# Lift factors computed on GpSimd and broadcast through DRAM; first-tile SiLU output buffer and related waits reworked

A Trainium2 kernel in raw Bass, reviewed for correctness before it was run.

## The reference

~~~python
import numpy as np
import jax
import jax.numpy as jnp
def _softmax(x, axis=-1):
    return jax.nn.softmax(x, axis=axis)
def _gelu(x):
    return jax.nn.gelu(x, approximate=True)
def _silu(x):
    return jax.nn.silu(x)
def _sigmoid(x):
    return jax.nn.sigmoid(x)
def _layernorm(x, axis=-1, eps=1e-05):
    m = jnp.mean(x, axis=axis, keepdims=True)
    v = jnp.var(x, axis=axis, keepdims=True)
    return (x - m) / jnp.sqrt(v + eps)
def _scatter_add(tgt, idx, src, axis=0):
    return tgt.at[idx].add(src)
def _segment_sum(src, seg, n):
    return jax.ops.segment_sum(src, seg, n)
kernel_name = 'mk_xattn_ffn_d1_seqx_r4_45d182'
def setup_inputs(seed: int=0):
    np.random.seed(seed)
    _w = jnp.asarray
    def _rec_inputs():
        import jax
        import jax.numpy as jnp
        _rk = jax.random.key(seed)
        x = 2.818e-05 + 1 * jax.random.normal(jax.random.fold_in(_rk, 1), (32, 128, 256), jnp.float32)
        _lenS = 128 - jax.random.randint(jax.random.fold_in(_rk, 7), (32,), 0, max(1, 128 // 4) + 1, jnp.int32)
        _lenS2 = 128 - jax.random.randint(jax.random.fold_in(_rk, 8), (32,), 0, max(1, 128 // 4) + 1, jnp.int32)
        _ctx_2048P = jax.random.normal(jax.random.fold_in(_rk, 11), (32, 16, 512), jnp.float32)
        _ctx_2048c = jax.random.dirichlet(jax.random.fold_in(_rk, 511), 0.3 * jnp.ones((16,), jnp.float32), (32, 128))
        _ctx_2048t = jnp.einsum('bsk,bkd->bsd', _ctx_2048c, _ctx_2048P)
        _ctx_2048t = _ctx_2048t * jax.lax.rsqrt(jnp.mean(jnp.square(_ctx_2048t)) + 1e-12) * 0.953939
        ctx_2048 = -0.000125008 + 0.999885 * (_ctx_2048t + 0.3 * jax.random.normal(jax.random.fold_in(_rk, 611), (32, 128, 512), jnp.float32))
        _validS = jnp.arange(128)[None, :] < _lenS[:, None]
        _validS2 = jnp.arange(128)[None, :] < _lenS2[:, None]
        _causal = jnp.tril(jnp.ones((128, 128), dtype=bool))
        mask_BxS2_fk1 = jnp.where(jnp.broadcast_to(_validS2[:, :], (32, 128)), 1.0, 0.0).astype(jnp.float32)
        return (x, ctx_2048, mask_BxS2_fk1)
    x, ctx_2048, mask_BxS2_fk1 = _rec_inputs()
    def _L0_xattn_setup():
        import jax, jax.numpy as jnp
        import numpy as np
        B, S, T = (32, 128, 128)
        SRC_SIZE, TGT_SIZE, OUT_SIZE, NUM_HEAD = (512, 256, 256, 8)
        HEAD_DIM = OUT_SIZE // NUM_HEAD
        key = jax.random.key(seed)
        ks = jax.random.split(key, 12)
        src = jax.random.normal(ks[0], (B, S, SRC_SIZE), dtype=jnp.float32)
        tgt = jax.random.normal(ks[1], (B, T, TGT_SIZE), dtype=jnp.float32)
        src_mask = (jax.random.uniform(ks[2], (B, S)) > 0.3).astype(jnp.float32)
        src_mask = src_mask.at[:, 0].set(1.0)
        tgt_mask = (jax.random.uniform(ks[3], (B, T)) > 0.3).astype(jnp.float32)
        tgt_mask = tgt_mask.at[:, 0].set(1.0)
        def lin(k, out_f, in_f):
            return jax.random.normal(k, (out_f, in_f), dtype=jnp.float32) / np.sqrt(in_f)
        W_src = lin(ks[4], 2 * OUT_SIZE, SRC_SIZE)
        b_src = jnp.zeros((2 * OUT_SIZE,), jnp.float32)
        W_tgt = lin(ks[5], OUT_SIZE, TGT_SIZE)
        b_tgt = jnp.zeros((OUT_SIZE,), jnp.float32)
        W_out = lin(ks[6], OUT_SIZE, OUT_SIZE + TGT_SIZE)
        b_out = jnp.zeros((OUT_SIZE,), jnp.float32)
        return {'src': src, 'tgt': tgt, 'src_mask': src_mask, 'tgt_mask': tgt_mask, 'W_src': W_src, 'b_src': b_src, 'W_tgt': W_tgt, 'b_tgt': b_tgt, 'W_out': W_out, 'b_out': b_out}
    _L0_xattn_all = _L0_xattn_setup()
    _L0_xattn_in = {k: v for k, v in _L0_xattn_all.items() if k in ('W_src', 'b_src', 'W_tgt', 'b_tgt', 'W_out', 'b_out')}
    del _L0_xattn_all
    def _L0_ffn_setup():
        import jax, jax.numpy as jnp
        import numpy as np
        D_IN, D_HID = (256, 1024)
        def _ternary(key, shape):
            return jax.random.randint(key, shape, -1, 2).astype(jnp.float32)
        def _tlin(x, w, s):
            return jnp.einsum('bsi,oi->bso', x, w) * s
        key = jax.random.key(seed)
        ks = jax.random.split(key, 12)
        inv = lambda fan: 1.0 / np.sqrt(fan).astype(np.float32)
        return {'x': jax.random.normal(ks[0], (4, 512, D_IN), dtype=jnp.float32), 'w1_w': _ternary(ks[1], (D_HID, D_IN)), 'w1_s': jax.random.uniform(ks[2], (D_HID,), dtype=jnp.float32) * inv(D_IN), 'w2_w': _ternary(ks[3], (D_HID, D_IN)), 'w2_s': jax.random.uniform(ks[4], (D_HID,), dtype=jnp.float32) * inv(D_IN), 'h1_w': _ternary(ks[5], (D_HID, D_HID)), 'h1_s': jax.random.uniform(ks[6], (D_HID,), dtype=jnp.float32) * inv(D_HID), 'h2_w': _ternary(ks[7], (D_HID, D_HID)), 'h2_s': jax.random.uniform(ks[8], (D_HID,), dtype=jnp.float32) * inv(D_HID), 'w3_w': _ternary(ks[9], (D_IN, D_HID)), 'w3_s': jax.random.uniform(ks[10], (D_IN,), dtype=jnp.float32) * inv(D_HID)}
    _L0_ffn_all = _L0_ffn_setup()
    _L0_ffn_in = {k: v for k, v in _L0_ffn_all.items() if k in ('w1_w', 'w1_s', 'w2_w', 'w2_s', 'h1_w', 'h1_s', 'h2_w', 'h2_s', 'w3_w', 'w3_s')}
    del _L0_ffn_all
    return {'x': x, 'ctx_2048': ctx_2048, 'mask_BxS2_fk1': mask_BxS2_fk1, 'L0_xattn_W_src': _L0_xattn_in['W_src'], 'L0_xattn_b_src': _L0_xattn_in['b_src'], 'L0_xattn_W_tgt': _L0_xattn_in['W_tgt'], 'L0_xattn_b_tgt': _L0_xattn_in['b_tgt'], 'L0_xattn_W_out': _L0_xattn_in['W_out'], 'L0_xattn_b_out': _L0_xattn_in['b_out'], 'L0_ffn_w1_w': _L0_ffn_in['w1_w'], 'L0_ffn_w1_s': _L0_ffn_in['w1_s'], 'L0_ffn_w2_w': _L0_ffn_in['w2_w'], 'L0_ffn_w2_s': _L0_ffn_in['w2_s'], 'L0_ffn_h1_w': _L0_ffn_in['h1_w'], 'L0_ffn_h1_s': _L0_ffn_in['h1_s'], 'L0_ffn_h2_w': _L0_ffn_in['h2_w'], 'L0_ffn_h2_s': _L0_ffn_in['h2_s'], 'L0_ffn_w3_w': _L0_ffn_in['w3_w'], 'L0_ffn_w3_s': _L0_ffn_in['w3_s']}
def reference(x, ctx_2048, mask_BxS2_fk1, L0_xattn_W_src, L0_xattn_b_src, L0_xattn_W_tgt, L0_xattn_b_tgt, L0_xattn_W_out, L0_xattn_b_out, L0_ffn_w1_w, L0_ffn_w1_s, L0_ffn_w2_w, L0_ffn_w2_s, L0_ffn_h1_w, L0_ffn_h1_s, L0_ffn_h2_w, L0_ffn_h2_s, L0_ffn_w3_w, L0_ffn_w3_s):
    import jax
    import jax.numpy as jnp
    def _L0_xattn_ref(src, tgt, src_mask, tgt_mask, W_src, b_src, W_tgt, b_tgt, W_out, b_out):
        import jax, jax.numpy as jnp
        import numpy as np
        B, S, T = (32, 128, 128)
        SRC_SIZE, TGT_SIZE, OUT_SIZE, NUM_HEAD = (512, 256, 256, 8)
        HEAD_DIM = OUT_SIZE // NUM_HEAD
        b, s, _ = src.shape
        t = tgt.shape[1]
        src_trans = jnp.einsum('bsf,of->bso', src, W_src) + b_src
        tgt_trans = jnp.einsum('btf,of->bto', tgt, W_tgt) + b_tgt
        src_trans = src_trans * src_mask[:, :, None]
        tgt_trans = tgt_trans * tgt_mask[:, :, None]
        src_key, src_val = jnp.split(src_trans, 2, axis=2)
        k = src_key.reshape(b, s, NUM_HEAD, HEAD_DIM)
        v = src_val.reshape(b, s, NUM_HEAD, HEAD_DIM)
        q = tgt_trans.reshape(b, t, NUM_HEAD, HEAD_DIM)
        scores = jnp.einsum('bthd,bshd->bhts', q, k) / np.sqrt(HEAD_DIM)
        scores = jnp.where(src_mask[:, None, None, :] == 0, -jnp.inf, scores)
        attn = jax.nn.softmax(scores, axis=-1)
        tgt_update = jnp.einsum('bhts,bshd->bthd', attn, v).reshape(b, t, OUT_SIZE)
        cat_tgt = jnp.concatenate([tgt, tgt_update], axis=2)
        return jnp.einsum('btf,of->bto', cat_tgt, W_out) + b_out
    def _L0_ffn_ref(x, w1_w, w1_s, w2_w, w2_s, h1_w, h1_s, h2_w, h2_s, w3_w, w3_s):
        import jax, jax.numpy as jnp
        import numpy as np
        D_IN, D_HID = (256, 1024)
        def _ternary(key, shape):
            return jax.random.randint(key, shape, -1, 2).astype(jnp.float32)
        def _tlin(x, w, s):
            return jnp.einsum('bsi,oi->bso', x, w) * s
        h = jax.nn.silu(_tlin(x, w1_w, w1_s)) * _tlin(x, w2_w, w2_s)
        h = jax.nn.gelu(_tlin(h, h1_w, h1_s), approximate=False)
        h = jax.nn.gelu(_tlin(h, h2_w, h2_s), approximate=False)
        return _tlin(h, w3_w, w3_s)
    x = x + _L0_xattn_ref(ctx_2048, _layernorm(x, axis=-1), mask_BxS2_fk1, mask_BxS2_fk1, L0_xattn_W_src, L0_xattn_b_src, L0_xattn_W_tgt, L0_xattn_b_tgt, L0_xattn_W_out, L0_xattn_b_out)
    x = x + _L0_ffn_ref(_layernorm(x, axis=-1), L0_ffn_w1_w, L0_ffn_w1_s, L0_ffn_w2_w, L0_ffn_w2_s, L0_ffn_h1_w, L0_ffn_h1_s, L0_ffn_h2_w, L0_ffn_h2_s, L0_ffn_w3_w, L0_ffn_w3_s)
    return x
_drawn_inputs = setup_inputs
def setup_inputs(seed=0):
    import zlib
    import numpy as np
    out = dict(_drawn_inputs(seed))
    spreads = {'L0_xattn_b_src': (0.0, 0.1), 'L0_xattn_b_tgt': (0.0, 0.1), 'L0_xattn_b_out': (0.0, 0.1)}
    factors = {}
    for name, (base, spread) in spreads.items():
        noise = np.random.default_rng([zlib.crc32(name.encode()), seed]).standard_normal(out[name].shape)
        drawn = base * np.exp(spread * noise) if base else spread * noise
        out[name] = jnp.asarray(drawn.astype(out[name].dtype))
    for name, factor in factors.items():
        out[name] = (out[name] * factor).astype(out[name].dtype)
    return out
~~~

## The kernel before

This version passed the check below.

Parts that the change does not touch are left out, as marked.

~~~python
import numpy as np
import concourse.bass as bass
from concourse import mybir
from contextlib import ExitStack
F32, F32R, I32 = mybir.dt.float32, mybir.dt.float32r, mybir.dt.int32
U16, BF16, F16 = mybir.dt.uint16, mybir.dt.bfloat16, mybir.dt.float16
ALU, ACT, AX = mybir.AluOpType, mybir.ActivationFunctionType, mybir.AxisListType
P = 128
B, D, DC, HID = 32, 256, 512, 1024
HEADS, DH = 8, 32
NB = 2
T = NB * P
TILES = B // NB
KD, KC, KH = D // P, DC // P, HID // P
ROWS = P // DH
SCALE = 1.0 / float(np.sqrt(DH))
EPS = 1e-5
LIFT = 2.0 ** 22
ROOM = 2.0 ** 26
BOUNDED = 2 * KD + KH
CH = 1024
CHUNKS = 2 * KD + 2 * KH + KH * D // CH
EARLY = 2 * KD
WARM = 8
PAD = 8
MASKED = -3.0e38
PER = dict(
# ... lines 28 to 37 left out
def program(nc, x, ctxT, mask_row, mask_col, wsT, wvT, wtT, woT, first_rows, second_rows, x_mask_1, w1T, w2T, h1T, h2T,
            w3T, out):
    st = ExitStack()
    with st:
        def sb(name, shape, dt=F32):
            return st.enter_context(nc.sbuf_tensor(name, shape, dt))
# ... lines 44 to 52 left out
        WK, WV = sb("WK", [P, KC, D]), sb("WV", [P, KC, D])
        WQ, WO = sb("WQ", [P, KD, D]), sb("WO", [P, 2 * KD, D])
        NC = 2 * KD + NB + 4 * KH
# ... lines 56 to 78 left out
        pr = [sb(f"pr{j}", [P, ROWS, KD, P]) for j in range(NB)]
        mx, nmx, den, rden = (sb(n, [P, NB, HEADS]) for n in ("mx", "nmx", "den", "rden"))
        pb = [sb(f"pb{j}", [P, ROWS, HEADS * DH]) for j in range(NB)]
        upd = sb("upd", [P, NB, KD, P])
        p_dram = [nc.dram_tensor(f"p_dram{j}", (ROWS, P, HEADS * DH), F32, kind="Internal").ap() for j in range(NB)]
        pT = [pr[j][:].rearrange("p r c s -> p (r c s)").rearrange("p (t h b) -> p t h b", t=ROWS, h=HEADS)
              for j in range(NB)]
        x_dram = nc.dram_tensor("x_dram", (ROWS, P, KD * NB * DH), F32, kind="Internal").ap()
        x2_dram = nc.dram_tensor("x2_dram", (ROWS, P, KD * NB * DH), F32, kind="Internal").ap()
        sizes_dram = nc.dram_tensor("sizes_dram", (P, 6), F32, kind="Internal").ap()
        all_sizes = pb[0][:].rearrange("p s n -> p (s n)")[:, 0:6 * P]
        def turned(buf):
            return buf[:].rearrange("p c t -> p (c t)").rearrange("p (a c j i) -> p a c j i", a=ROWS, c=KD, j=NB)
        x1, res, xn2 = sb("x1", [P, NB, D]), sb("res", [P, NB, D]), sb("xn2", [P, NB, D])
        sb("pad", [P, PAD])
        x2h, x2l = sb("x2h", [P, KD, T], F32R), sb("x2l", [P, KD, T], F32R)
        hAh = sb("hAh", [P, KH, T], F32R)
        hAl, gA = with_raw("hAl", KH, T)
        hBh, tile1_home = with_raw("hBh", KH, T)
        hBl, gB = with_raw("hBl", KH, T)
# ... lines 99 to 120 left out
        F = [st.enter_context(nc.psum_tensor(f"F{i}", [P, 2, T], F32)) for i in range(2)]
        G = [st.enter_context(nc.psum_tensor(f"G{i}", [P, 2 * T], F32)) for i in range(2)]
        S = st.enter_context(nc.psum_tensor("S", [P, ROWS, NB, KD, P], F32))
# ... lines 124 to 144 left out
        def mid_bank(f, q):
            if q in (6, 10) and isinstance(f, int) and (f == TILES - 1 or f in (0, TILES - 2) and q == 6):
                return G[0][:].rearrange("p (h t) -> p h t", h=2)
            return F[q % 2][:]
        def is_first(f):
            return isinstance(f, int) and f == 0
        def g_pair(f, q):
            if q >= 8 or is_first(f):
                return g[:, q % 2]
            return (gA, gB)[q // 4][:, 2 * (q % 4):2 * (q % 4) + 2, :]
        def sem(name):
            return st.enter_context(nc.semaphore(name))
        x_loaded = sem("x_loaded")
        x_loaded_1 = sem("x_loaded_1")
        ctx_loaded = sem("ctx_loaded")
        ctx_loaded_1 = sem("ctx_loaded_1")
        mrow_loaded = sem("mrow_loaded")
        mcol_loaded = sem("mcol_loaded")
        xn_ready = sem("xn_ready")
        xt_ready = sem("xt_ready")
# ... lines 165 to 212 left out
        xn2_ready = sem("xn2_ready")
        x2t_done = sem("x2t_done")
        x2hi_ready = sem("x2hi_ready")
        x2_ready = sem("x2_ready")
        x2f_ready = sem("x2f_ready")
        gscols_ready = sem("gscols_ready")
        squares_ready = sem("squares_ready")
        sizes_ready = sem("sizes_ready")
        scales_squared = sem("scales_squared")
        sizes_written = sem("sizes_written")
        sizes_loaded = sem("sizes_loaded")
        whole_ready = sem("whole_ready")
        inverse_roots = sem("inverse_roots")
        lift_steps = sem("lift_steps")
        lifted_cols_ready = sem("lifted_cols_ready")
        in_lift = sem("in_lift")
        gate_done = sem("gate_done")
        up_done = sem("up_done")
        sil_ready = sem("sil_ready")
        g_ready = sem("g_ready")
        mid_done = sem("mid_done")
        gelu_ready = sem("gelu_ready")
# ... lines 235 to 258 left out
        stats_seen = sem("stats_seen")
        def at(name, tile, k):
            value = tile * PER[name] + k
            return max(value, 0) if isinstance(value, int) else value
# ... lines 263 to 294 left out
        def _(sp):
# ... lines 296 to 298 left out
            def load_mask_row(m):
# ... lines 300 to 302 left out
                sp.wait_ge(mask_bias_ready, at("mask_bias_ready", last, 1))
                sp.dma_start(mrow, mask_row[bass.ds(m, 1)].broadcast_to([P, T])).then_inc(mrow_loaded, 16)
            def load_mask_col(m):
                sp.wait_ge(v_ready, at("v_ready", m - 1, 2))
# ... lines 307 to 312 left out
            def write_p(a, j):
                sp.wait_ge(pb_ready, at("pb_ready", a - 1, j + 1))
                sp.dma_start(p_dram[j].rearrange("s p n -> p s n"), pb[j][:]).then_inc(p_written[j], 16)
            def read_p(a, j):
                sp.wait_ge(p_written[j], at("p_written", a - 1, 16))
                for s in range(ROWS):
                    sp.dma_start(pr[j][s * DH:(s + 1) * DH].rearrange("p r c s -> p (r c s)").rearrange("p (t n) -> p t n", t=ROWS),
# ... lines 320 to 333 left out
                if not isinstance(a, int) or a > 1:
                    sp.wait_ge(x2T_loaded, at("x2T_loaded", a - 2, 64))
                sp.dma_start(x2_dram.rearrange("q p n -> p q n"), xt2[:].rearrange("p q c j i -> p q (c j i)")).then_inc(x2_written, 16)
                sp.wait_ge(x2_ready, at("x2_ready", a - 1, 2))
                sp.wait_ge(x2f_ready, at("x2f_ready", a - 1, 2))
                sp.wait_ge(x2_written, at("x2_written", a - 1, 16))
                for q in range(ROWS):
                    sp.dma_start(x2T[q * DH:(q + 1) * DH].rearrange("p a c j i -> p a (c j i)"),
                                 x2_dram[q].rearrange("(a b) n -> b a n", b=DH)).then_inc(x2T_loaded, 16)
            def spread_sizes():
                sp.wait_ge(sizes_ready, 3)
                sp.dma_start(sizes_dram, sizes).then_inc(sizes_written, 16)
                sp.wait_ge(sizes_written, 16)
                sp.wait_ge(p_written[0], 16)
                sp.dma_start(all_sizes, sizes_dram.rearrange("p n -> (p n)").unsqueeze(0).broadcast_to([P, 6 * P])).then_inc(sizes_loaded, 16)
            def store(f):
                for j in range(NB):
                    sp.wait_ge(y_ready, at("y_ready", f, j + 1))
                    sp.dma_start(out[bass.ds(f * NB + j, 1)].rearrange("o p n -> (o p) n"),
                                 y[:, j, :]).then_inc(stored[j], 16)
            def tile(f, a, m):
                if m is not None:
                    load_ctx(m)
                    load_mask_row(m)
                if a is not None:
                    write_p(a, 0)
                    write_p(a, 1)
                    read_p(a, 0)
                    read_p(a, 1)
                if m is not None:
                    load_mask_col(m)
                    load_x(m)
                if a is not None:
                    turn_x2(a)
                if is_first(f):
                    spread_sizes()
                if m is not None:
                    turn_x(m)
                store(f)
            def load_chunks(ns):
                for n in ns:
                    src, raw, _ = chunks[n]
                    sp.dma_start(raw, src).then_inc(chunk_loaded[n], 16)
            sp.dma_start(x_in[:], x[0]).then_inc(x_loaded, 16)
            for k in range(KC):
# ... lines 379 to 429 left out
        def _(pe):
            mm = nc.tensor.matmul
            def transposes_x(a):
# ... lines 433 to 435 left out
                elif not isinstance(a, int) or a > 1:
                    pe.wait_ge(sil_ready, at("sil_ready", a - 2, KH - 2))
                for j in range(NB):
                    for c in range(KD):
# ... lines 440 to 817 left out
        @block.scalar
        def _(act):
            fn = nc.scalar.activation
            def silu(f, q):
                gate_bank, _ = gate_banks(q)
                if q == 0 and isinstance(f, int) and f == 0:
                    act.wait_ge(gscols_ready, 1)
                for p in (2 * q, 2 * q + 1):
                    act.wait_ge(gate_done, at("gate_done", f, q + 1))
                    if is_first(f) and q > 1:
                        act.wait_ge(h_ready, q - 1)
                    fn(g_pair(f, q)[:, p % 2, :], gate_bank[:, p % 2, :], ACT.Silu, scale=gscols[:, p:p + 1]).then_inc(sil_ready, 1)
            def gelu(f, q):
                if is_first(f) or q > 9:
                    act.wait_ge(h_ready, at("h_ready", f, q - 1))
                act.wait_ge(mid_done, at("mid_done", f, q - 3))
                for m in (0, 1):
                    col = KH + 2 * q + m
                    scale = scols[:, col:col + 1] if is_first(f) else lifted_cols[:, col - KH:col - KH + 1]
                    fn(g_pair(f, q)[:, m, :], mid_bank(f, q)[:, m, :], ACT.Gelu, scale=scale).then_inc(gelu_ready, 1)
            def copy_xnT(a):
                act.wait_ge(xt_done, at("xt_done", a, 1))
                act.wait_ge(q_done, at("q_done", a - 1, 1))
                act.wait_ge(xnO_ready, at("xnO_ready", a - 1, 1))
                fn(xnT[:].rearrange("p c t -> p (c t)"), xt_bank(a), ACT.Copy).then_inc(xnT_ready, 1)
            def keep_xnT(a):
                if isinstance(a, int) and a < 3:
# ... lines 845 to 848 left out
                if isinstance(a, int) and a < 3:
                    fn(xnO[:], xnT[:], ACT.Copy).then_inc(xnO_ready, 1)
                else:
                    for k in range(KD):
# ... lines 853 to 875 left out
            def scale_v(a):
# ... lines 877 to 879 left out
                for j in range(NB):
                    fn(v[:, j, :], vb[:, j, :], ACT.Copy, scale=mcol[:, j:j + 1]).then_inc(v_ready, 1)
            def copy_pT_0(j):
                act.wait_ge(pt_done, 2 * j + 1)
                fn(pr[j][:, :, 0, :], p_banks[j][0].rearrange("p (r t) -> p r t", r=ROWS), ACT.Copy).then_inc(ptA_ready, 1)
            def copy_upd_0(j):
                act.wait_ge(av_done, at("av_done", 0, j + 1))
                fn(upd[:, j].rearrange("p c t -> p (c t)"), tail_banks[j][:, 0:KD * P], ACT.Copy).then_inc(upd_ready, 1)
            def x2_hi_0(j):
                act.wait_ge(x2t_done, at("x2t_done", 0, j + 1))
                fn(x2h[:, :, j * P:(j + 1) * P], tail_banks[j][:, 0:KD * P].rearrange("p (c t) -> p c t", c=KD),
                   ACT.Copy).then_inc(x2hi_ready, 1)
            def copy_upd(a):
                act.wait_ge(av_done, at("av_done", a, 2))
                act.wait_ge(o_done, at("o_done", a - 1, 2))
                fn(upd[:].rearrange("p j c t -> p (j c t)"), G[0][:], ACT.Copy).then_inc(upd_ready, 2)
            def x2_hi(a):
                act.wait_ge(x2T_loaded, at("x2T_loaded", a - 1, 64))
                act.wait_ge(up_done, at("up_done", a - 1, 4))
                for k in range(KD):
                    fn(x2h[:, k, :].rearrange("p (j a i) -> p a j i", j=NB, a=ROWS), x2T[:, :, k], ACT.Copy).then_inc(x2hi_ready, 1)
            def look(ns):
                for n in ns:
                    act.wait_ge(chunk_loaded[n], 16)
                    looked = on_act.index(n)
                    act.wait_ge(act_looked, max(looked - 1, 0))
                    fn(look_out[:, looked % 2, :], low_halves(n), ACT.Copy,
                       accum_out=low_bits[:, n:n + 1]).then_inc(act_looked, 1)
            def sum_squares(ns):
                for n in ns:
                    _, _, W = chunks[n]
# ... lines 911 to 913 left out
            def tile(f, a, n):
# ... lines 915 to 920 left out
                if first:
                    copy_xnT(2)
                    look(on_act[15:])
                if a is not None:
                    if not early:
                        exps(a, 0)
                    if first:
                        scale_v(1)
                    exps(a, 1)
                for q in range(4, 12):
                    gelu(f, q)
                    if first and q == 5:
                        act.wait_ge(raw_loaded, 80)
                    if first and q in (5, 6, 7):
                        sum_squares(((0, 1), (2, 3), (4, 5))[q - 5])
                    if a is not None and q == 7:
                        copy_upd(a)
                        if n is not None:
                            scale_v(n)
# ... lines 940 to 951 left out
            act.wait_ge(consts_ready, 2)
            fn(act_set[:], neg_half[:, 0:1], ACT.Exp).then_inc(act_set_ready, 1)
            copy_xnT(0)
            keep_xnT(0)
# ... lines 956 to 966 left out
            look(on_act[6:7])
            keep_xnT(1)
            look(on_act[7:8])
            act.wait_ge(firsts_loaded, 16)
            fn(gscols[:], scols[:, 0:2 * KH], ACT.Copy, scale=1.0 / LIFT).then_inc(gscols_ready, 1)
            x2_hi_0(0)
            x2_hi_0(1)
            look(on_act[8:10])
            tile(0, 1, 2)
            act.wait_ge(lifted_cols_ready, 3)
            with act.Fori(1, TILES - 3) as i:
                tile(i, i + 1, i + 2)
            tile(TILES - 3, TILES - 2, TILES - 1)
            tile(TILES - 2, TILES - 1, None)
            tile(TILES - 1, None, None)
        @block.vector
        def _(dve):
            V = nc.vector
            def keep_residual(f):
# ... lines 986 to 998 left out
            def ln1_apply(a):
# ... lines 1000 to 1004 left out
                for j in range(NB):
                    V.tensor_scalar(xn[:, j, :], x_of(a)[:, j, :], mv1[:, j, 0:1], rs1[:, j:j + 1],
                                        ALU.subtract, ALU.mult).then_inc(xn_ready, 1)
            def mask_bias(a):
                wait_mrow(dve, a)
                V.tensor_scalar(mbias[:], mrow_of(a), 0.0, MASKED, ALU.is_equal, ALU.mult).then_inc(mask_bias_ready, 1)
            def bias_mask_k(a, cs=range(KD)):
                wait_mrow(dve, a)
                dve.wait_ge(scores_done, at("scores_done", a - 1, 1))
                dve.wait_ge(k_done, at("k_done", a, 2))
                for c in cs:
                    V.scalar_tensor_tensor(kT[:, c, :], k_part(a, c), bcols[:, c:c + 1],
                                           mrow_of(a), ALU.add, ALU.mult).then_inc(kT_ready, 1)
            def bias_mask_q(a):
                wait_mrow(dve, a)
                dve.wait_ge(scores_done, at("scores_done", a - 1, 1))
                for c in range(KD):
# ... lines 1022 to 1025 left out
                    V.scalar_tensor_tensor(qT[:, c, :], q_part(a, c), bcols[:, KD + c:KD + c + 1],
                                           mrow_of(a), ALU.add, ALU.mult).then_inc(qT_ready, 1)
            def bias_v(a):
                dve.wait_ge(v_done, at("v_done", a, 1))
                dve.wait_ge(v_ready, at("v_ready", a - 1, 2))
                dve.wait_ge(firsts_loaded, 16)
                V.tensor_tensor(vb[:], v_bank(a).rearrange("p (j n) -> p j n", j=NB),
                                    bv_bc.unsqueeze(1).broadcast_to([P, NB, D]), ALU.add).then_inc(vb_ready, 1)
            def bias_v_0():
                dve.wait_ge(v_done, at("v_done", 0, 1))
                dve.wait_ge(bv_masked, 1)
                dve.wait_ge(vb_ready, at("vb_ready", 0, 1))
                for j in range(NB):
                    V.scalar_tensor_tensor(v[:, j, :], v_bank(0)[:, j * D:(j + 1) * D], mcol_0[:, j:j + 1], vb[:, j, :],
                                           ALU.mult, ALU.add).then_inc(v_ready, 1)
            def mask_scores(a, j):
                dve.wait_ge(scores_done, at("scores_done", a, 1))
                dve.wait_ge(av_done, at("av_done", a - 1, 2))
                dve.wait_ge(mask_bias_ready, at("mask_bias_ready", a, 1))
                bias = mbias[:, j * P:(j + 1) * P].unsqueeze(1).unsqueeze(1).broadcast_to([P, ROWS, KD, P])
                V.tensor_tensor(pr[j][:], S[:, :, j, :, :], bias, ALU.add).then_inc(masked, 1)
            def row_max(a, j):
                dve.wait_ge(masked, at("masked", a, j + 1))
                V.tensor_reduce(mx[:, j, :], pr[j][:].rearrange("p r c s -> p (r c) s"),
                                AX.X, ALU.max).then_inc(max_ready, 1)
                dve.wait_ge(max_ready, at("max_ready", a, j + 1))
                dve.wait_ge(exp_ready, at("exp_ready", a - 1, j + 1))
# ... lines 1053 to 1101 left out
            def turn_blocks(a, j):
                dve.wait_ge(probs_ready, at("probs_ready", a, j + 1))
                dve.wait_ge(p_written[j], at("p_written", a - 1, 0))
                V.transpose(pb[j][:].rearrange("p s (h b) -> p h s b", b=DH),
                            pr[j][:].rearrange("p r c (s b) -> p (r c) s b", b=DH)).then_inc(pb_ready, 1)
            def residual_ln2_stats_0(j):
                dve.wait_ge(o_done, at("o_done", 0, j + 1))
                dve.wait_ge(xb_ready, at("xb_ready", 0, 2))
                V.tensor_tensor(x1[:, j, :], o_banks[j][:, 0:D], xb[:, j, :], ALU.add).then_inc(x1_ready, 1)
                dve.wait_ge(x1_ready, at("x1_ready", 0, j + 1))
                V.bn_stats(st2[:, j, :], x1[:, j, :]).then_inc(stats2, 1)
# ... lines 1113 to 1116 left out
                V.tensor_scalar(ve2[:, j:j + 1], mv2[:, j, 1:2], LIFT ** -2, EPS * LIFT ** -2,
                                ALU.mult, ALU.add).then_inc(veps2, 1)
            def ln2_apply_0(j):
                dve.wait_ge(rstd2, at("rstd2", 0, j + 1))
                V.tensor_scalar(xn2[:, j, :], x1[:, j, :], mv2[:, j, 0:1], rs2[:, j:j + 1],
                                ALU.subtract, ALU.mult).then_inc(xn2_ready, 1)
            def x2_lo_0(j):
                dve.wait_ge(x2hi_ready, at("x2hi_ready", 0, j + 1))
# ... lines 1125 to 1132 left out
            def residual_ln2_stats(a):
                dve.wait_ge(o_done, at("o_done", a, 2))
                dve.wait_ge(xb_ready, at("xb_ready", a, 2))
                V.tensor_tensor(x1[:], G[1][:].rearrange("p (j n) -> p j n", j=NB), xb[:], ALU.add).then_inc(x1_ready, 2)
                dve.wait_ge(x1_ready, at("x1_ready", a, 2))
                for j in range(NB):
# ... lines 1139 to 1143 left out
                dve.wait_ge(stats2, at("stats2", a, 4))
                V.tensor_scalar(ve2[:], mv2[:, :, 1], LIFT ** -2, EPS * LIFT ** -2, ALU.mult, ALU.add).then_inc(veps2, 2)
            def ln2_apply(a):
                dve.wait_ge(rstd2, at("rstd2", a, 2))
# ... lines 1148 to 1151 left out
                for j in range(NB):
                    V.tensor_scalar(xn2[:, j, :], x1[:, j, :], mv2[:, j, 0:1], rs2[:, j:j + 1],
                                        ALU.subtract, ALU.mult).then_inc(xn2_ready, 1)
            def x2_lo(a):
                dve.wait_ge(x2hi_ready, at("x2hi_ready", a, 2))
# ... lines 1157 to 1170 left out
                dve.wait_ge(xn2_ready, at("xn2_ready", a, 2))
                if not isinstance(a, int) or a > 1:
                    dve.wait_ge(x2_written, at("x2_written", a - 2, 16))
                for j in range(NB):
                    V.transpose(xt2[:, :, :, j, :].rearrange("p q c i -> p c q i"),
                                xn2[:, j, :].rearrange("p (c q b) -> p c q b", c=KD, q=ROWS)).then_inc(xt2_ready, 1)
            def gate_times_up(f, q):
                _, up_bank = gate_banks(q)
                dve.wait_ge(up_done, at("up_done", f, q + 1))
                if q == 0 and isinstance(f, int) and f == 0:
                    dve.wait_ge(gscols_ready, 1)
                scales = gscols[:, KH:2 * KH] if is_first(f) else lifted_cols[:, 0:KH]
                for p in (2 * q, 2 * q + 1):
                    gate = g_pair(f, q)[:, p % 2, :]
                    dve.wait_ge(sil_ready, at("sil_ready", f, p + 1))
                    V.scalar_tensor_tensor(gate, up_bank[:, p % 2, :], scales[:, p:p + 1],
                                               gate, ALU.mult, ALU.mult).then_inc(g_ready, 1)
            def split(f, q):
                hi, lo = ((hAh, hAl), (hBh, hBl), (hAh, hAl))[q // 4]
                if q < 8 and not is_first(f):
                    lo = (hAq, hBq)[q // 4]
                pair = slice(2 * (q % 4), 2 * (q % 4) + 2)
                whole_g = g_pair(f, q)
                if q < 4:
                    dve.wait_ge(g_ready, at("g_ready", f, 2 * q + 2))
                    dve.wait_ge(out_done, at("out_done", f - 1, 2))
                elif q < 8:
# ... lines 1198 to 1204 left out
                if 4 <= q < 8 and not is_first(f):
                    V.tensor_scalar(whole_g, whole_g, lift[:, 1:2], None, ALU.mult).then_inc(in_lift, 1)
                    dve.wait_ge(in_lift, at("in_lift", f - 1, q - 3))
                V.tensor_copy(hi[:, pair, :], whole_g).then_inc(hi_ready, 1)
                dve.wait_ge(hi_ready, at("hi_ready", f, q + 1))
                V.tensor_tensor(lo[:, pair, :], whole_g, hi[:, pair, :].bitcast(F32),
                                ALU.subtract).then_inc(h_ready, 1)
            def size_columns():
                dve.wait_ge(squares_ready, BOUNDED)
                gates = squares[:, 0:2 * KD].rearrange("p (w k) -> p w k", w=2)
                V.tensor_reduce(sizes[:, 0:2], gates, AX.X, ALU.add).then_inc(sizes_ready, 1)
                V.tensor_reduce(sizes[:, 2:3], squares[:, 2 * KD:], AX.X, ALU.add).then_inc(sizes_ready, 1)
                V.tensor_tensor(lifted_cols, scols[:, 0:3 * KH], scols[:, 0:3 * KH], ALU.mult).then_inc(scales_squared, 1)
                dve.wait_ge(scales_squared, 1)
                V.tensor_reduce(sizes[:, 3:6], lifted_cols.rearrange("p (w k) -> p w k", w=3), AX.X, ALU.max).then_inc(sizes_ready, 1)
            def lift_from_sizes():
                dve.wait_ge(sizes_loaded, 16)
                each = all_sizes.rearrange("p (s n) -> p n s", n=6)
                V.tensor_reduce(whole[:, 0:3], each[:, 0:3], AX.X, ALU.add).then_inc(lift_steps, 1)
                V.tensor_reduce(whole[:, 3:6], each[:, 3:6], AX.X, ALU.max).then_inc(lift_steps, 1)
                dve.wait_ge(lift_steps, 2)
                V.tensor_tensor(whole[:, 0:3], whole[:, 0:3], whole[:, 3:6], ALU.mult).then_inc(whole_ready, 1)
            def lift_columns():
                dve.wait_ge(inverse_roots, 1)
                V.scalar_tensor_tensor(lift[:, 0:1], whole[:, 3:4], ROOM / 16.0 ** 2, whole[:, 4:5], ALU.mult, ALU.mult).then_inc(lift_steps, 1)
                dve.wait_ge(lift_steps, 3)
                V.tensor_tensor(lift[:, 1:2], lift[:, 0:1], whole[:, 5:6], ALU.mult).then_inc(lift_steps, 1)
                dve.wait_ge(lift_steps, 4)
                V.tensor_scalar(lift, lift, 2.0 ** 40, 2.0 ** -80, ALU.min, ALU.max).then_inc(lift_steps, 1)
                dve.wait_ge(lift_steps, 5)
                V.tensor_scalar(lift.bitcast(I32), lift.bitcast(I32), 0x7F800000, None, ALU.bitwise_and).then_inc(lift_steps, 1)
                dve.wait_ge(lift_steps, 6)
                V.tensor_scalar(unlift.bitcast(I32), lift.bitcast(I32), -1.0, float(254 << 23), ALU.mult, ALU.add).then_inc(lift_steps, 1)
                V.tensor_scalar(lifted_cols[:, 0:KH], gscols[:, KH:2 * KH], lift[:, 0:1], None, ALU.mult).then_inc(lifted_cols_ready, 1)
                dve.wait_ge(lift_steps, 7)
                V.tensor_scalar(lifted_cols[:, KH:2 * KH], scols[:, 2 * KH:3 * KH], unlift[:, 0:1], None, ALU.mult).then_inc(lifted_cols_ready, 1)
                V.tensor_scalar(lifted_cols[:, 2 * KH:3 * KH], scols[:, 3 * KH:4 * KH], unlift[:, 1:2], None, ALU.mult).then_inc(lifted_cols_ready, 1)
                dve.wait_ge(lifted_cols_ready, 3)
            def scale_out(f, j):
                dve.wait_ge(out_done, at("out_done", f, j + 1))
                if j == 0 and isinstance(f, int) and f == 0:
                    dve.wait_ge(seconds_loaded, 16)
                dve.wait_ge(stored[j], at("stored", f - 1, 16))
                V.tensor_tensor(y[:, j, :], F[j][:, 0, :], s3_bc, ALU.mult).then_inc(scaled[j], 1)
            def add_residual(f, j):
                dve.wait_ge(scaled[j], at("scaled", f, 1))
                V.tensor_tensor(y[:, j, :], y[:, j, :], res[:, j, :], ALU.add).then_inc(y_ready, 1)
            def count_low_bits(i, last):
                dve.wait_ge(act_looked, sum(n < last for n in on_act))
                dve.wait_ge(pool_looked, sum(n < last for n in on_pool))
                V.tensor_reduce(low_most[:, i:i + 1], low_bits[:, 0:last], AX.X, ALU.max).then_inc(counted, 1)
            def raise_flag(i):
                dve.wait_ge(low_summed, i + 1)
                V.tensor_scalar(flag[:, i:i + 1], most[:, i:i + 1], 0.0, 1.0, ALU.is_equal, ALU.mult).then_inc(flag_ready, 1)
            def tile(f, a, n, m):
                first = isinstance(f, int) and f == 0
# ... lines 1261 to 1304 left out
                    split(f, q)
                if n is not None:
                    mask_scores(n, 0)
                    row_max(n, 0)
                if a is not None:
                    residual_ln2_stats(a)
                    ln2_apply(a)
                    turn_x2(a)
                split(f, 8)
                if n is not None:
                    mask_scores(n, 1)
                if first:
                    row_max(n, 1)
                    size_columns()
                split(f, 9)
                if m is not None:
                    ln1_stats(m)
                    ln1_apply(m)
                elif n is not None:
                    normalise(n, 0)
                    turn_blocks(n, 0)
                split(f, 10)
                if m is not None:
                    turn_x(m)
                if a is not None:
                    x2_lo(a)
                split(f, 11)
                if first:
                    lift_from_sizes()
                elif n is not None:
                    row_max(n, 1)
                scale_out(f, 0)
                if a is None:
                    add_residual(f, 0)
                scale_out(f, 1)
                if first:
                    lift_columns()
                if a is not None:
                    add_residual(f, 0)
# ... lines 1344 to 1385 left out
        def _(pool):
            Gp = nc.gpsimd
            def inverse_std1(a):
                pool.wait_ge(veps1, at("veps1", a, 1))
                Gp.tensor_tensor(rs1[:], ve1[:], neg_half[:, 0:NB], ALU.pow).then_inc(rstd1, 1)
            def add_bias(a):
                wait_x(pool, a)
                pool.wait_ge(x1_ready, at("x1_ready", a - 1, 2))
                pool.wait_ge(seconds_loaded, 16)
                for j in range(NB):
                    Gp.tensor_tensor(xb[:, j, :], x_of(a)[:, j, :], bo_bc, ALU.add).then_inc(xb_ready, 1)
            def inverse_std2(a):
                pool.wait_ge(veps2, at("veps2", a, 2))
                Gp.tensor_tensor(rs2[:], ve2[:], neg_half[:, 0:NB], ALU.pow).then_inc(rstd2, 2)
            def inverse_std2_0(j):
                pool.wait_ge(veps2, at("veps2", 0, j + 1))
                Gp.tensor_tensor(rs2[:, j:j + 1], ve2[:, j:j + 1], neg_half[:, 0:1], ALU.pow).then_inc(rstd2, 1)
            def sum_low_bits(i):
                pool.wait_ge(counted, i + 1)
                Gp.tensor_reduce(most[:, i:i + 1], low_most[:, i:i + 1], AX.C, ALU.max).then_inc(low_summed, 1)
            def mask_bv():
                pool.wait_ge(firsts_loaded, 16)
                Gp.tensor_scalar(vb[:, 0, :], bv_bc, mcol_0[:, 0:1], None, ALU.mult).then_inc(bv_masked, 1)
                Gp.tensor_scalar(vb[:, 1, :], bv_bc, mcol_0[:, 1:2], None, ALU.mult).then_inc(vb_ready, 1)
            def look(n):
                pool.wait_ge(chunk_loaded[n], 16)
                Gp.tensor_reduce(low_bits[0:1, n:n + 1], low_halves(n), AX.XYZWC, ALU.max).then_inc(pool_looked, 1)
            def cast(n):
                _, raw, W = chunks[n]
                for ns, looked in ((on_act, act_looked), (on_pool, pool_looked)):
                    if n in ns:
                        pool.wait_ge(looked, ns.index(n) + 1)
                Gp.tensor_copy(W, raw).then_inc(chunk_cast, 1)
            def tile(a, n, m):
                inverse_std2(a)
                if n is not None:
                    add_bias(n)
                if m is not None:
                    inverse_std1(m)
            pool.memset(neg_half[:], -0.5).then_inc(consts_ready, 1)
            pool.memset(low_bits[:], 0.0).then_inc(consts_ready, 1)
            pool.memset(ident[:], 0.0).then_inc(consts_ready, 1)
            pool.wait_ge(consts_ready, 3)
            pool.affine_select(out=ident[:], in_=ident[:], compare_op=ALU.not_equal, fill=1.0, base=0,
                               pattern=[[-1, P]], channel_multiplier=1).then_inc(consts_ready, 1)
            inverse_std1(0)
            mask_bv()
            for n in range(EARLY - 1):
                cast(n)
            add_bias(0)
            pool.wait_ge(mask_bias_ready, at("mask_bias_ready", 1, 1))
            cast(EARLY - 1)
            inverse_std1(1)
            pool.wait_ge(xn_ready, at("xn_ready", 1, 2))
            cast(EARLY)
            inverse_std2_0(0)
            sum_low_bits(0)
            cast(EARLY + 1)
            inverse_std2_0(1)
            pool.wait_ge(xn2_ready, at("xn2_ready", 0, 2))
            look(on_pool[0])
            cast(EARLY + 2)
            inverse_std1(2)
            pool.wait_ge(h_ready, at("h_ready", 0, 1))
            cast(EARLY + 3)
            cast(EARLY + 4)
            pool.wait_ge(h_ready, at("h_ready", 0, 2))
            look(on_pool[1])
            cast(EARLY + 5)
            cast(EARLY + 6)
            pool.wait_ge(h_ready, at("h_ready", 0, 3))
            cast(EARLY + 7)
            sum_low_bits(1)
            add_bias(1)
            pool.wait_ge(probs_ready, at("probs_ready", 1, 2))
            for n in range(EARLY + KH, CHUNKS - 2):
                if n % 2 == 0:
                    pool.wait_ge(h_ready, at("h_ready", 0, 5 + (n - EARLY - KH) // 2))
                cast(n)
            for n in range(CHUNKS - 2, CHUNKS):
                cast(n)
            tile(1, 2, 3)
            pool.wait_ge(whole_ready, 1)
            Gp.tensor_tensor(whole[:, 3:6], whole[:, 0:3], neg_half[:], ALU.pow).then_inc(inverse_roots, 1)
            with pool.Fori(2, TILES - 2) as a:
                tile(a, a + 1, a + 2)
            tile(TILES - 2, TILES - 1, None)
            tile(TILES - 1, None, None)
def kernel(x, ctx_2048, mask_BxS2_fk1, L0_xattn_W_src, L0_xattn_b_src, L0_xattn_W_tgt, L0_xattn_b_tgt,
           L0_xattn_W_out, L0_xattn_b_out, L0_ffn_w1_w, L0_ffn_w1_s, L0_ffn_w2_w, L0_ffn_w2_s, L0_ffn_h1_w,
           L0_ffn_h1_s, L0_ffn_h2_w, L0_ffn_h2_s, L0_ffn_w3_w, L0_ffn_w3_s):
    import concourse.bacc as bacc
    from concourse.bass_utils import run_bass_kernel_spmd
    A = np.asarray
# ... lines 1480 to 1503 left out
    ins = [nc.dram_tensor(n, a.shape, mybir.dt.from_np(a.dtype), kind="ExternalInput").ap() for n, a in arrays.items()]
    out = nc.dram_tensor("out", (B, P, D), F32, kind="ExternalOutput").ap()
# ... lines 1506 to 1509 left out
~~~

## The change

The two lift factors are now worked out once, up to the mask that makes them powers of two, on partition 0 by GpSimd, instead of on all 128 partitions by VectorE and GpSimd from a broadcast table of sizes. Only these two numbers go through DRAM to every partition, and the column sums are started earlier so that the chain hides behind tile 0. In tile 0 the SiLU results go to the idle `gB` buffer, so ScalarE no longer waits for VectorE to split earlier pairs. ScalarE's wait for the lifted columns moves to just before the first GELU that reads them.

~~~diff
--- before.py
+++ after.py
@@ -84,10 +84,9 @@
         pT = [pr[j][:].rearrange("p r c s -> p (r c s)").rearrange("p (t h b) -> p t h b", t=ROWS, h=HEADS)
               for j in range(NB)]
         x_dram = nc.dram_tensor("x_dram", (ROWS, P, KD * NB * DH), F32, kind="Internal").ap()
         x2_dram = nc.dram_tensor("x2_dram", (ROWS, P, KD * NB * DH), F32, kind="Internal").ap()
-        sizes_dram = nc.dram_tensor("sizes_dram", (P, 6), F32, kind="Internal").ap()
-        all_sizes = pb[0][:].rearrange("p s n -> p (s n)")[:, 0:6 * P]
+        lift_dram = nc.dram_tensor("lift_dram", (1, 2), F32, kind="Internal").ap()
         def turned(buf):
             return buf[:].rearrange("p c t -> p (c t)").rearrange("p (a c j i) -> p a c j i", a=ROWS, c=KD, j=NB)
         x1, res, xn2 = sb("x1", [P, NB, D]), sb("res", [P, NB, D]), sb("xn2", [P, NB, D])
         sb("pad", [P, PAD])
@@ -151,8 +150,10 @@
         def g_pair(f, q):
             if q >= 8 or is_first(f):
                 return g[:, q % 2]
             return (gA, gB)[q // 4][:, 2 * (q % 4):2 * (q % 4) + 2, :]
+        def silu_pair(f, q):
+            return gB[:, 2 * q:2 * q + 2, :] if is_first(f) else g_pair(f, q)
         def sem(name):
             return st.enter_context(nc.semaphore(name))
         x_loaded = sem("x_loaded")
         x_loaded_1 = sem("x_loaded_1")
@@ -218,12 +219,12 @@
         gscols_ready = sem("gscols_ready")
         squares_ready = sem("squares_ready")
         sizes_ready = sem("sizes_ready")
         scales_squared = sem("scales_squared")
-        sizes_written = sem("sizes_written")
-        sizes_loaded = sem("sizes_loaded")
-        whole_ready = sem("whole_ready")
-        inverse_roots = sem("inverse_roots")
+        bound_steps = sem("bound_steps")
+        lift_found = sem("lift_found")
+        lift_written = sem("lift_written")
+        lift_loaded = sem("lift_loaded")
         lift_steps = sem("lift_steps")
         lifted_cols_ready = sem("lifted_cols_ready")
         in_lift = sem("in_lift")
         gate_done = sem("gate_done")
@@ -339,14 +340,13 @@
                 sp.wait_ge(x2_written, at("x2_written", a - 1, 16))
                 for q in range(ROWS):
                     sp.dma_start(x2T[q * DH:(q + 1) * DH].rearrange("p a c j i -> p a (c j i)"),
                                  x2_dram[q].rearrange("(a b) n -> b a n", b=DH)).then_inc(x2T_loaded, 16)
-            def spread_sizes():
-                sp.wait_ge(sizes_ready, 3)
-                sp.dma_start(sizes_dram, sizes).then_inc(sizes_written, 16)
-                sp.wait_ge(sizes_written, 16)
-                sp.wait_ge(p_written[0], 16)
-                sp.dma_start(all_sizes, sizes_dram.rearrange("p n -> (p n)").unsqueeze(0).broadcast_to([P, 6 * P])).then_inc(sizes_loaded, 16)
+            def spread_lift():
+                sp.wait_ge(lift_found, 1)
+                sp.dma_start(lift_dram, whole[0:1, 0:2]).then_inc(lift_written, 16)
+                sp.wait_ge(lift_written, 16)
+                sp.dma_start(lift, lift_dram.broadcast_to([P, 2])).then_inc(lift_loaded, 16)
             def store(f):
                 for j in range(NB):
                     sp.wait_ge(y_ready, at("y_ready", f, j + 1))
                     sp.dma_start(out[bass.ds(f * NB + j, 1)].rearrange("o p n -> (o p) n"),
@@ -365,9 +365,9 @@
                     load_x(m)
                 if a is not None:
                     turn_x2(a)
                 if is_first(f):
-                    spread_sizes()
+                    spread_lift()
                 if m is not None:
                     turn_x(m)
                 store(f)
             def load_chunks(ns):
@@ -823,11 +823,9 @@
                 if q == 0 and isinstance(f, int) and f == 0:
                     act.wait_ge(gscols_ready, 1)
                 for p in (2 * q, 2 * q + 1):
                     act.wait_ge(gate_done, at("gate_done", f, q + 1))
-                    if is_first(f) and q > 1:
-                        act.wait_ge(h_ready, q - 1)
-                    fn(g_pair(f, q)[:, p % 2, :], gate_bank[:, p % 2, :], ACT.Silu, scale=gscols[:, p:p + 1]).then_inc(sil_ready, 1)
+                    fn(silu_pair(f, q)[:, p % 2, :], gate_bank[:, p % 2, :], ACT.Silu, scale=gscols[:, p:p + 1]).then_inc(sil_ready, 1)
             def gelu(f, q):
                 if is_first(f) or q > 9:
                     act.wait_ge(h_ready, at("h_ready", f, q - 1))
                 act.wait_ge(mid_done, at("mid_done", f, q - 3))
@@ -926,8 +924,10 @@
                         exps(a, 0)
                     if first:
                         scale_v(1)
                     exps(a, 1)
+                if not first:
+                    act.wait_ge(lifted_cols_ready, 3)
                 for q in range(4, 12):
                     gelu(f, q)
                     if first and q == 5:
                         act.wait_ge(raw_loaded, 80)
@@ -972,9 +972,8 @@
             x2_hi_0(0)
             x2_hi_0(1)
             look(on_act[8:10])
             tile(0, 1, 2)
-            act.wait_ge(lifted_cols_ready, 3)
             with act.Fori(1, TILES - 3) as i:
                 tile(i, i + 1, i + 2)
             tile(TILES - 3, TILES - 2, TILES - 1)
             tile(TILES - 2, TILES - 1, None)
@@ -1176,16 +1175,18 @@
                                 xn2[:, j, :].rearrange("p (c q b) -> p c q b", c=KD, q=ROWS)).then_inc(xt2_ready, 1)
             def gate_times_up(f, q):
                 _, up_bank = gate_banks(q)
                 dve.wait_ge(up_done, at("up_done", f, q + 1))
+                if is_first(f) and q > 1:
+                    dve.wait_ge(h_ready, q - 1)
                 if q == 0 and isinstance(f, int) and f == 0:
                     dve.wait_ge(gscols_ready, 1)
                 scales = gscols[:, KH:2 * KH] if is_first(f) else lifted_cols[:, 0:KH]
                 for p in (2 * q, 2 * q + 1):
-                    gate = g_pair(f, q)[:, p % 2, :]
+                    gate, sil = g_pair(f, q)[:, p % 2, :], silu_pair(f, q)[:, p % 2, :]
                     dve.wait_ge(sil_ready, at("sil_ready", f, p + 1))
                     V.scalar_tensor_tensor(gate, up_bank[:, p % 2, :], scales[:, p:p + 1],
-                                               gate, ALU.mult, ALU.mult).then_inc(g_ready, 1)
+                                               sil, ALU.mult, ALU.mult).then_inc(g_ready, 1)
             def split(f, q):
                 hi, lo = ((hAh, hAl), (hBh, hBl), (hAh, hAl))[q // 4]
                 if q < 8 and not is_first(f):
                     lo = (hAq, hBq)[q // 4]
@@ -1216,28 +1217,15 @@
                 V.tensor_reduce(sizes[:, 2:3], squares[:, 2 * KD:], AX.X, ALU.add).then_inc(sizes_ready, 1)
                 V.tensor_tensor(lifted_cols, scols[:, 0:3 * KH], scols[:, 0:3 * KH], ALU.mult).then_inc(scales_squared, 1)
                 dve.wait_ge(scales_squared, 1)
                 V.tensor_reduce(sizes[:, 3:6], lifted_cols.rearrange("p (w k) -> p w k", w=3), AX.X, ALU.max).then_inc(sizes_ready, 1)
-            def lift_from_sizes():
-                dve.wait_ge(sizes_loaded, 16)
-                each = all_sizes.rearrange("p (s n) -> p n s", n=6)
-                V.tensor_reduce(whole[:, 0:3], each[:, 0:3], AX.X, ALU.add).then_inc(lift_steps, 1)
-                V.tensor_reduce(whole[:, 3:6], each[:, 3:6], AX.X, ALU.max).then_inc(lift_steps, 1)
-                dve.wait_ge(lift_steps, 2)
-                V.tensor_tensor(whole[:, 0:3], whole[:, 0:3], whole[:, 3:6], ALU.mult).then_inc(whole_ready, 1)
             def lift_columns():
-                dve.wait_ge(inverse_roots, 1)
-                V.scalar_tensor_tensor(lift[:, 0:1], whole[:, 3:4], ROOM / 16.0 ** 2, whole[:, 4:5], ALU.mult, ALU.mult).then_inc(lift_steps, 1)
-                dve.wait_ge(lift_steps, 3)
-                V.tensor_tensor(lift[:, 1:2], lift[:, 0:1], whole[:, 5:6], ALU.mult).then_inc(lift_steps, 1)
-                dve.wait_ge(lift_steps, 4)
-                V.tensor_scalar(lift, lift, 2.0 ** 40, 2.0 ** -80, ALU.min, ALU.max).then_inc(lift_steps, 1)
-                dve.wait_ge(lift_steps, 5)
+                dve.wait_ge(lift_loaded, 16)
                 V.tensor_scalar(lift.bitcast(I32), lift.bitcast(I32), 0x7F800000, None, ALU.bitwise_and).then_inc(lift_steps, 1)
-                dve.wait_ge(lift_steps, 6)
+                dve.wait_ge(lift_steps, 1)
                 V.tensor_scalar(unlift.bitcast(I32), lift.bitcast(I32), -1.0, float(254 << 23), ALU.mult, ALU.add).then_inc(lift_steps, 1)
                 V.tensor_scalar(lifted_cols[:, 0:KH], gscols[:, KH:2 * KH], lift[:, 0:1], None, ALU.mult).then_inc(lifted_cols_ready, 1)
-                dve.wait_ge(lift_steps, 7)
+                dve.wait_ge(lift_steps, 2)
                 V.tensor_scalar(lifted_cols[:, KH:2 * KH], scols[:, 2 * KH:3 * KH], unlift[:, 0:1], None, ALU.mult).then_inc(lifted_cols_ready, 1)
                 V.tensor_scalar(lifted_cols[:, 2 * KH:3 * KH], scols[:, 3 * KH:4 * KH], unlift[:, 1:2], None, ALU.mult).then_inc(lifted_cols_ready, 1)
                 dve.wait_ge(lifted_cols_ready, 3)
             def scale_out(f, j):
@@ -1310,13 +1298,14 @@
                     residual_ln2_stats(a)
                     ln2_apply(a)
                     turn_x2(a)
                 split(f, 8)
+                if first:
+                    size_columns()
                 if n is not None:
                     mask_scores(n, 1)
                 if first:
                     row_max(n, 1)
-                    size_columns()
                 split(f, 9)
                 if m is not None:
                     ln1_stats(m)
                     ln1_apply(m)
@@ -1328,11 +1317,9 @@
                     turn_x(m)
                 if a is not None:
                     x2_lo(a)
                 split(f, 11)
-                if first:
-                    lift_from_sizes()
-                elif n is not None:
+                if n is not None and not first:
                     row_max(n, 1)
                 scale_out(f, 0)
                 if a is None:
                     add_residual(f, 0)
@@ -1421,8 +1408,25 @@
                 if n is not None:
                     add_bias(n)
                 if m is not None:
                     inverse_std1(m)
+            def find_lift():
+                w = whole[0:1]
+                pool.wait_ge(sizes_ready, 3)
+                Gp.tensor_reduce(w[:, 0:3], sizes[:, 0:3], AX.C, ALU.add).then_inc(bound_steps, 1)
+                Gp.tensor_reduce(w[:, 3:6], sizes[:, 3:6], AX.C, ALU.max).then_inc(bound_steps, 1)
+                pool.wait_ge(bound_steps, 2)
+                Gp.tensor_tensor(w[:, 0:3], w[:, 0:3], w[:, 3:6], ALU.mult).then_inc(bound_steps, 1)
+                pool.wait_ge(bound_steps, 3)
+                Gp.tensor_tensor(w[:, 3:6], w[:, 0:3], neg_half[0:1], ALU.pow).then_inc(bound_steps, 1)
+                pool.wait_ge(bound_steps, 4)
+                Gp.tensor_tensor(w[:, 0:1], w[:, 3:4], w[:, 4:5], ALU.mult).then_inc(bound_steps, 1)
+                pool.wait_ge(bound_steps, 5)
+                Gp.tensor_scalar(w[:, 0:1], w[:, 0:1], ROOM / 16.0 ** 2, None, ALU.mult).then_inc(bound_steps, 1)
+                pool.wait_ge(bound_steps, 6)
+                Gp.tensor_tensor(w[:, 1:2], w[:, 0:1], w[:, 5:6], ALU.mult).then_inc(bound_steps, 1)
+                pool.wait_ge(bound_steps, 7)
+                Gp.tensor_scalar(w[:, 0:2], w[:, 0:2], 2.0 ** 40, 2.0 ** -80, ALU.min, ALU.max).then_inc(lift_found, 1)
             pool.memset(neg_half[:], -0.5).then_inc(consts_ready, 1)
             pool.memset(low_bits[:], 0.0).then_inc(consts_ready, 1)
             pool.memset(ident[:], 0.0).then_inc(consts_ready, 1)
             pool.wait_ge(consts_ready, 3)
@@ -1463,11 +1467,12 @@
                     pool.wait_ge(h_ready, at("h_ready", 0, 5 + (n - EARLY - KH) // 2))
                 cast(n)
             for n in range(CHUNKS - 2, CHUNKS):
                 cast(n)
-            tile(1, 2, 3)
-            pool.wait_ge(whole_ready, 1)
-            Gp.tensor_tensor(whole[:, 3:6], whole[:, 0:3], neg_half[:], ALU.pow).then_inc(inverse_roots, 1)
+            inverse_std2(1)
+            add_bias(2)
+            find_lift()
+            inverse_std1(3)
             with pool.Fori(2, TILES - 2) as a:
                 tile(a, a + 1, a + 2)
             tile(TILES - 2, TILES - 1, None)
             tile(TILES - 1, None, None)
~~~

## The check

The check is the build for the chip, then a run in the instruction-level simulator with its race detector on. The run must end, and the outputs must be finite and agree with the reference within bounds. The ways it can end:

A. it passes
B. a data race: two accesses to the same memory (SBUF, PSUM or DRAM) that nothing orders, a PSUM bank conflict among them
C. a semaphore race: a wait that different increments can meet, or an increment or clear that is not ordered with a wait and can change what the wait sees
D. deadlock or hang: instructions wait on each other for ever, whether the build finds the cycle, the simulator stops, or the run times out
E. NaN or inf turns up in an output or on the way
F. wrong values: finite, but they differ from the reference by more than the check allows
G. a read of memory that was never written or still holds another tile's data, or an access out of bounds
H. the build refuses the kernel: no space, an operand or instruction that the hardware rules do not allow, or a check of the builder such as low-precision accumulation
I. the chip stops the program with an error

## The review, before the run

**SiLU into `gB` in tile 0 (least trusted).** `gB` is the raw view that `with_raw("hBl", KH, T)` returns with `hBl`.
- Indices `2*q:2*q+2` for q 0..3 cover exactly its 8 slots.
- ScalarE writes, and VectorE reads after `sil_ready` reaches p+1. VectorE overwrites the bytes as `hBl` only in `split(0, 4..7)`, after `split(0, 3)` has waited for `g_ready` 8. RAW, WAR and WAW are therefore ordered.
- Tile 1's `gelu` writes `gB` after `mid_done` of tile 1, as before.
- The open point is whether a left-out line keeps something else in `hBl` this early, such as `look_out` or tile-1 data. Tile 1 has its own `tile1_home` in `hBh`. The square dumps run while `split(0, 4..7)` fills `hBl`, so they cannot live there. No shown line puts anything in `gB`.

**`g` in tile 0.** The reuse guard moved to VectorE: `dve.wait_ge(h_ready, q - 1)`. For q=2 it needs `split(0,0)`, and for q=3 `split(0,1)`. In the old code `gate_times_up(0,2)` and `gate_times_up(0,3)` each waited for a SiLU that itself waited for `h_ready` 1 and 2, so `split(0,0)` already precedes the first and `split(0,1)` the second in VectorE's order. The self-wait cannot lock.

**Lost ScalarE ordering.** `transposes_x(2)` waits for `sil_ready` 6. That covers the gate-bank reads of SiLU 0..5 without help from `h_ready`.

Tile 1's SiLU no longer starts after `lifted_cols_ready`, and it writes `gA`, the raw side of `hAl`, which tile 0's output matmul may still read. Loop trips from 2 onward run the same ScalarE body with no such prior wait and passed, so the loop's own ordering should serve trip 1. The left-out TensorE order at the 0-to-1 boundary is not visible.

**Semaphore counts.**
- `bound_steps`: two reduces give 2, then 3, 4, 5, 6 and 7. Each wait matches, and the clamp raises `lift_found` to 1.
- `lift_steps`: now 1 after the mask and 2 after `unlift`, with waits 1 and 2.
- `sizes_ready` is 3 and `lifted_cols_ready` is 3.
- Both DMAs add 16 to their own semaphore. Four semaphores leave and four arrive.

**Deadlock.**
- GpSimd now runs `inverse_std2(1)`, `add_bias(2)`, `find_lift()`, `inverse_std1(3)`. `find_lift` needs `size_columns`, which sits after `split(0,8)` and before `ln1_apply(3)`, the consumer of `inverse_std1(3)`.
- `size_columns` needs 12 squares from ScalarE. ScalarE's `gelu(0,10)` needs only `split(0,8)`. `gelu(0,11)` needs `split(0,9)`, but the old order also put `size_columns` before that split.
- Moving it ahead of `mask_scores(2,1)` and `row_max(2,1)` matters only if the squares depend on those. The shown `exps(a, 1)` runs in the next tile.
- SP's `spread_lift` holds the old slot, after `turn_x2(1)`. VectorE waits for it later than before, in `lift_columns`.

**Memory order.**
- `whole[0:1]` is written and read by GpSimd with a wait at each dependence. This is what the Trainium skill's "GPSIMD Engine Reference" asks for when one core reads another core's result.
- SP reads `whole` after `lift_found`. The DRAM read-back follows `lift_written` 16, and VectorE follows `lift_loaded` 16.
- `lifted_cols` as scratch is finished before the final write, through `sizes_ready`, `lift_found` and `lift_loaded`.

**Shapes and legality.**
- The reduces take [128,3] to [1,3] over `AX.C`, which the kernel already uses on GpSimd with `max`. `add` is new here.
- `neg_half[0:1]` is [1,3], since the old `pow` took `neg_half[:]` against three columns.
- `lift_dram.broadcast_to([P, 2])` starts from (1,2), like the mask-row load.
- No GpSimd operand is in PSUM.

**Numerics.** The lift is still r3·r4·ROOM/256 and that times r5, clamped and masked to a power of two. Only rounding order differs. ScalarE's wait precedes every GELU that reads `lifted_cols`, and SiLU reads `gscols`.

Chances: A 0.74, B 0.10, C 0.02, D 0.05, E 0.01, F 0.03, G 0.01, H 0.03, I 0.01.
Forecast: A.

## The result

The version passed the check. It also gave the right result on a Trainium2 chip.

## Why

The run passed and the chip's result was right, so every place below held. Except where left-out lines are named, the reasons come from the printed lines. No run with a part left out is shown, so each slip named here is marked not run.

**The SiLU buffer in tile 0.** ScalarE now writes `gB[:, 2 * q:2 * q + 2, :]`, the raw view of `hBl`, in eight separate slots.
- VectorE reads each slot after `dve.wait_ge(sil_ready, at("sil_ready", f, p + 1))`.
- VectorE first overwrites `hBl` in `split(0, 4)`. By then `split(0, 3)` has waited for `g_ready` 8, so all eight products are done.
- Keeping the SiLU in `g` while dropping ScalarE's `h_ready` wait would have let pair 2 land on pair 0 while `split(0, 0)` might still read it (not run).

**The guard that changed engine.** VectorE is now the first to write `g` again in tile 0, under `dve.wait_ge(h_ready, q - 1)`. Pair 2 waits for `split(0, 0)` and pair 3 for `split(0, 1)`. The old version passed with `gate_times_up(0, 2)` and `gate_times_up(0, 3)` each needing a SiLU that itself needed `h_ready` 1 and 2. Those splits therefore already stood earlier in VectorE's code, and the new wait cannot lock the engine against itself.

**The moved `lifted_cols_ready` wait.** ScalarE now waits before `for q in range(4, 12)`. That still precedes every GELU that reads `lifted_cols`, and the SiLU takes its scale from `gscols`. The data path should give this order as well: `lift_columns` ends with `dve.wait_ge(lifted_cols_ready, 3)` before VectorE forms tile 1's products, and the matmul behind tile 1's `mid_done` needs those products, though its lines are left out.

The old wait also did a second job. `lift_columns` stands behind `scale_out(0, 1)`, which waits for tile 0's output matmul. The old wait thereby held tile 1's SiLU writes into `gA` until the matmul had finished with `hAl`. That cover is gone. The later loop trips never had it and passed, and trip 1 now passes too. The lines that supply the order, probably on TensorE, are left out.

**The GpSimd chain.** `bound_steps` rises to 2 on the two reduces and then by one per step to 7. Every wait names the count of the step before it. Each in-place use of `whole[0:1]` is therefore ordered, overwrites included. SP starts on `lift_found`, reads the DRAM back after `lift_written` 16, and VectorE starts on `lift_loaded` 16.

**Counts left on VectorE.** `lift_steps` now has only two increments, and the waits were lowered to 1 and 2. A leftover wait for 6 or 7 would never have been met (not run).

**Order against deadlock.** On VectorE, `size_columns` stands before `ln1_apply(3)`. On GpSimd, `find_lift()` stands before `inverse_std1(3)`. GpSimd waits for the sizes, gets them, and then serves the normalisation. Had `size_columns` stood after `ln1_apply(3)`, VectorE would have waited at `ln1_apply(3)` for GpSimd's root while GpSimd waited at `find_lift()` for the sizes (not run).

**Numbers.** The formula is the same, and the mask with `0x7F800000` leaves a power of two. A different rounding could at most move the lift by one binade, and `unlift` is formed from the same lift.

The evidence does not settle where `look_out` and the dump of the squares live, nor the TensorE order between tiles 0 and 1. It also gives no timing.

## On a chip

The Trainium skill's "GPSIMD Engine Reference" says consecutive Pool instructions do not order the Q7 cores against each other, so a chip can read stale bytes where one core reads what another wrote; nothing shown says whether the simulator models this. Here the code puts a `bound_steps` wait at every dependent step, and the chip run gave the right result.

## The review in hindsight

The forecast was right. The deciding step was to take each removed wait and ask what else gave the same order: "`split(0, 3)` has waited for `g_ready` 8" for `gB`, and the argument from the old code's order for the `h_ready` wait on VectorE. Setting `size_columns` and `find_lift` against `inverse_std1(3)` on both engines ruled out the cycle that the new GpSimd order could have made; what the squares wait for stayed partly in left-out lines.

Two steps were weaker than they looked. "The square dumps run while `split(0, 4..7)` fills `hBl`, so they cannot live there" infers a location from timing. A firmer argument was at hand: the first `sum_squares` shown follows `gelu(0, 5)`, which waits for `h_ready` 4, so all SiLU reads are over by then, wherever the dump goes.

The review also saw that tile 1's SiLU lost the `lifted_cols_ready` wait and that it writes `gA`. It did not trace why that wait had mattered: it passed through `scale_out(0, 1)` and so through tile 0's `out_done`. The comparison with later loop trips was still the right one.

## What to carry to other kernels

When a wait is moved or dropped, list everything it ordered through the waiting engine's other instructions, not only the data it names. Then find the wait that now gives each order. When a result moves to a borrowed buffer, find the buffer's earlier users and its next writer, and check that the first borrowed write comes after the former and that the latter waits for the last reader. When a chain moves to another engine, recount the increments that remain on the old one, and put a wait at every dependent GpSimd step.
